# A change to a kernel

A Trainium2 kernel in raw Bass. Each change is traced through the code before it is run; then its result is given, and at the end why.

## The inputs

From the reference program:

~~~python
kernel_name = 'mk_prb_d1_jaxref_r4_b363d1'
_drawn_inputs = setup_inputs
def setup_inputs(seed: int=0):
    np.random.seed(seed)
    _w = jnp.asarray
    def _L0_attn_setup():
        import jax, jax.numpy as jnp
        import numpy as np
        BSZ, L, D, N = (2, 512, 256, 16)
        key = jax.random.key(seed)
        ks = jax.random.split(key, 6)
        x = jax.random.normal(ks[0], (BSZ, L, D), dtype=jnp.float32)
        A = -0.5 - 0.5 * jax.random.uniform(ks[1], (D, N), dtype=jnp.float32)
        s = 1.0 / np.sqrt(D)
        W_delta = jax.random.normal(ks[2], (D, D), dtype=jnp.float32) * s
        delta_bias = jnp.zeros((D,), dtype=jnp.float32)
        W_B = jax.random.normal(ks[3], (D * N, D), dtype=jnp.float32) * s
        W_C = jax.random.normal(ks[4], (D * N, D), dtype=jnp.float32) * s
        return {'x': x, 'A': A, 'W_delta': W_delta, 'delta_bias': delta_bias, 'W_B': W_B, 'W_C': W_C}
    _L0_attn_in = _L0_attn_setup()
    def _L0_ffn_setup():
        import jax, jax.numpy as jnp
        import numpy as np
        E = 8
        K = 2
        D = 256
        P = 1024
        key = jax.random.key(seed)
        ks = jax.random.split(key, 8)
        s = lambda fan_in: 1.0 / np.sqrt(fan_in)
        x = jax.random.normal(ks[0], (2, 512, D), dtype=jnp.float32)
        W1 = jax.random.normal(ks[1], (E, D, P), dtype=jnp.float32) * s(D)
        b1 = jax.random.normal(ks[2], (E, P), dtype=jnp.float32) * 0.01
        W2 = jax.random.normal(ks[3], (E, P, D), dtype=jnp.float32) * s(P)
        b2 = jax.random.normal(ks[4], (E, D), dtype=jnp.float32) * 0.01
        Wr = jax.random.normal(ks[5], (D, E), dtype=jnp.float32) * s(D)
        br = jax.random.normal(ks[6], (E,), dtype=jnp.float32) * 0.01
        return {'x': x, 'W1': W1, 'b1': b1, 'W2': W2, 'b2': b2, 'Wr': Wr, 'br': br}
    _L0_ffn_in = _L0_ffn_setup()
    _d = {'L0_attn_x': _L0_attn_in['x'], 'L0_attn_A': _L0_attn_in['A'], 'L0_attn_W_delta': _L0_attn_in['W_delta'], 'L0_attn_delta_bias': _L0_attn_in['delta_bias'], 'L0_attn_W_B': _L0_attn_in['W_B'], 'L0_attn_W_C': _L0_attn_in['W_C'], 'L0_ffn_W1': _L0_ffn_in['W1'], 'L0_ffn_b1': _L0_ffn_in['b1'], 'L0_ffn_W2': _L0_ffn_in['W2'], 'L0_ffn_b2': _L0_ffn_in['b2'], 'L0_ffn_Wr': _L0_ffn_in['Wr'], 'L0_ffn_br': _L0_ffn_in['br']}
    _x0 = _d['L0_attn_x']
    _d['L0_attn_x'] = jax.random.normal(jax.random.fold_in(jax.random.key(seed), 1), (2, 2048, 256), dtype=_x0.dtype)
    del _x0
    return _d
def setup_inputs(seed=0):
    import zlib
    import numpy as np
    out = dict(_drawn_inputs(seed))
    spreads = {'L0_attn_delta_bias': (0.0, 0.1)}
    factors = {'L0_ffn_b1': 38.052, 'L0_ffn_b2': 25.632, 'L0_ffn_br': 5.714}
    for name, (base, spread) in spreads.items():
        noise = np.random.default_rng([zlib.crc32(name.encode()), seed]).standard_normal(out[name].shape)
        drawn = base * np.exp(spread * noise) if base else spread * noise
        out[name] = jnp.asarray(drawn.astype(out[name].dtype))
    for name, factor in factors.items():
        out[name] = (out[name] * factor).astype(out[name].dtype)
    return out
~~~

## The kernel

This version passes the check below. Parts that the changes do not touch are left out, as marked.

~~~python
from contextlib import ExitStack
import concourse.bass as bass
import concourse.mybir as mybir
from concourse.alu_op_type import AluOpType as ALU
F32 = mybir.dt.float32
F16 = mybir.dt.float16
I32 = mybir.dt.int32
U32 = mybir.dt.uint32
ACT = mybir.ActivationFunctionType
AX = mybir.AxisListType
P = 128
B, L, D = 2, 2048, 256
T = B * L
N = 16
E = 8
F = 1024
KC = D // P
FC = F // P
NT = T // P
CH = 512
CT = CH // P
NCH = T // CH
RCH = L // CH
EPS = 1e-5
WSCALE = 64.0
BT = 256
BS = BT // P
NBLK = 2 * T // BT + E - 1
NSLOT = NBLK * BT
MAXB = T // BT
BIG = 3.0e38
TILES = KC * N
PIECE = 1024
NPIECE = 4
class Chain:
    def __init__(self, eng, sem):
        self.eng, self.sem, self.n = eng, sem, 0
# ... lines 38 to 44 left out
        for kc in range(KC):
# ... lines 46 to 51 left out
def softplus_parts(nc, act, keep, src, z_ready, z_count, chain, chain_at, taken, ln_done):
    act.wait_ge(z_ready, z_count)
    for hf in range(KC):
        bias = keep["dbias"][:, hf:hf + 1]
        nc.scalar.activation(keep["zt"][:, hf], src[hf][:], ACT.Abs, scale=1.0 / WSCALE, bias=bias).then_inc(chain, 1)
        ins = nc.scalar.activation(keep["rel"][:, hf], src[hf][:], ACT.Relu, scale=1.0 / WSCALE, bias=bias)
        if taken is not None:
            ins.then_inc(taken, 1)
    act.wait_ge(chain, chain_at + KC)
    nc.scalar.activation(keep["zt"][:], keep["zt"][:], ACT.Exp, scale=-1.0).then_inc(chain, 1)
    act.wait_ge(chain, chain_at + (KC + 1))
    nc.scalar.activation(keep["zt"][:], keep["zt"][:], ACT.Ln, bias=1.0).then_inc(ln_done, 1)
def prologue(nc, io, keep, banks, ctx):
    def sb(name, shape, dt):
        return ctx.enter_context(nc.sbuf_tensor(name, shape, dt))
    def sem(name):
        return ctx.enter_context(nc.semaphore(name))
    GN = 2
    GW = GN * D
    NG = N // GN
    stB, stC = (keep["yall"][:, m:m + 2].rearrange("p a b c -> p (a b c)").rearrange(
        "p (r c m) -> p r c m", r=2, c=KC) for m in (0, 2))
    xall = keep["xall"]
    xcur = sb("xcur", [P, 2, CT, D], F32)
    stWd = sb("stWd", [P, KC, D], F32)
    Wd = keep["Wd"]
# ... lines 78 to 82 left out
    rstd = sb("rstd", [P, NT], F32)
    va = sb("va", [P, NT], F32)
    vb = sb("vb", [P, NT], F32)
    ident = keep["ident"]
    ones = sb("ones", [P, P], F16)
    tri = sb("tri", [P, P], F16)
    rev = sb("rev", [P, E], F32)
# ... lines 90 to 93 left out
    zero = keep["yall"][:, NCH - 1, 0, 0:D]
# ... lines 95 to 97 left out
    XP = 4
    x_in = [sem(f"x_in{k}") for k in range(XP)]
    consts = sem("consts")
# ... lines 101 to 109 left out
    var_ready = sem("var_ready")
    std_ready = sem("std_ready")
    xn_ready = sem("xn_ready")
    xn_kept = sem("xn_kept")
    c_scaled = sem("c_scaled")
    xt_ready = sem("xt_ready")
    xt_hi = sem("xt_hi")
    xt_lo = sem("xt_lo")
    gap_ready = sem("gap_ready")
    gap_exp = sem("gap_exp")
    cnt_ready = sem("cnt_ready")
# ... lines 121 to 128 left out
    WB = keep["WB"][:].rearrange("p h c n d -> p h c (n d)")
    WC = keep["WC"][:].rearrange("p h c n d -> p h c (n d)")
    xT = keep["xT"]
    def router_sb(name):
        return sb(name, [P, NT, E], F32)
# ... lines 134 to 136 left out
    M = sb("M", [P, E, NT], F32)
    cs = sb("cs", [P, E, NT], F32)
    rowc = sb("rowc", [P, E], F16)
    before = sb("before", [P, E], F32)
# ... lines 141 to 146 left out
    ebf = sb("ebf", [P, NBLK], F32)
    def xt_at(part, kc, i, par, lo=0, n=CH):
        return xT[:, bass.ds(i * 2 + par, 1), part, kc, lo:lo + n].squeeze(1)
    block = ctx.enter_context(nc.Block())
    @block.sync
    def _(sp):
        for k in range(XP):
            tiles = slice(k * NT // XP, (k + 1) * NT // XP)
            sp.dma_start(xall[:, tiles, :], io["x_tok"][:, tiles, :]).then_inc(x_in[k], 16)
        sp.dma_start(stWd[:], io["WdT"].rearrange("(c p) m -> p c m", p=P)).then_inc(small_in, 16)
        sp.dma_start(stWr[:], io["Wr"].rearrange("(c p) m -> p c m", p=P)).then_inc(small_in, 16)
        sp.dma_start(brb[:], io["br"].partition_broadcast(P)).then_inc(small_in, 16)
        sp.dma_start(keep["A"][:], io["A"].rearrange("(h p) n -> p h n", p=P)).then_inc(small_in, 16)
        sp.dma_start(keep["dbias"][:], io["dbias"]).then_inc(small_in, 16)
        with sp.Fori(0, NG // 2) as i:
            for par in range(2):
                sp.wait_ge(b_lo, i * 2 + (par + 1))
                sp.wait_ge(c_lo, i * 2 + (par + 1))
                at = i * (2 * GW) + par * GW
                sp.dma_start(stB[:, par], wb_v[:, :, bass.ds(at, GW)]).then_inc(wgrp_in[par], 16)
                sp.dma_start(stC[:, par], wc_v[:, :, bass.ds(at, GW)]).then_inc(wgrp_in[par], 16)
        sp.wait_ge(zero_set, 1)
        sp.dma_start(io["xs"].rearrange("(p r) d -> p r d", p=P),
                     zero.unsqueeze(1).broadcast_to([P, NSLOT // P, D])).then_inc(keep["zeros_out"], 16)
    @block.gpsimd
    def _(pool):
        pool.sem_inc(c_lo, 2)
        nc.gpsimd.memset(zero, 0.0).then_inc(zero_set, 1)
        nc.gpsimd.memset(ident[:], 0.0)
        nc.gpsimd.memset(tri[:], 1.0)
        nc.gpsimd.memset(ones[:], 1.0)
        nc.gpsimd.memset(wscale[:], WSCALE)
        nc.gpsimd.memset(one_r[:], 1.0).then_inc(consts, 1)
        pool.wait_ge(consts, 1)
        nc.gpsimd.affine_select(out=ident[:], in_=ident[:], compare_op=ALU.not_equal, fill=1.0, base=0,
                                pattern=[[-1, P]], channel_multiplier=1)
        nc.gpsimd.affine_select(out=tri[:], in_=tri[:], compare_op=ALU.is_gt, fill=0.0, base=0,
                                pattern=[[1, P]], channel_multiplier=-1)
        nc.gpsimd.iota(rev[:], pattern=[[-1, E]], base=E, channel_multiplier=0,
                       allow_small_or_imprecise_dtypes=True)
        nc.gpsimd.iota(thr[:], pattern=[[BT, MAXB]], base=0, channel_multiplier=0,
                       allow_small_or_imprecise_dtypes=True)
        nc.gpsimd.iota(blk[:], pattern=[[1, NBLK]], base=0, channel_multiplier=0,
                       allow_small_or_imprecise_dtypes=True).then_inc(consts, 1)
        with pool.Fori(0, NG // 2) as i:
            for par in range(2):
                pool.wait_ge(c_hi, i * 2 + (par + 1))
                nc.gpsimd.tensor_tensor(stC[:, par], stC[:, par],
                                        wscale[:].unsqueeze(2).broadcast_to(list(stC[:, par].shape)),
                                        ALU.mult).then_inc(c_scaled, 1)
                pool.wait_ge(c_scaled, i * 2 + (par + 1))
                at = i * (2 * GW) + par * GW
                nc.gpsimd.tensor_tensor(WC[:, 1, :, bass.ds(at, GW)], stC[:, par], WC[:, 0, :, bass.ds(at, GW)],
                                        ALU.subtract).then_inc(c_lo, 1)
        pool.wait_ge(ln_ready, 1)
        nc.gpsimd.tensor_tensor(dcur[:, 0], rel[:, 0], zt[:, 0], ALU.add).then_inc(delta_ready, 1)
        pool.wait_ge(delta_ready, 1)
    @block.scalar
    def _(act):
        act.wait_ge(small_in, 80)
        nc.scalar.activation(stWd[:], stWd[:], ACT.Copy, scale=WSCALE).then_inc(act_chain, 1)
        nc.scalar.activation(stWr[:], stWr[:], ACT.Copy, scale=WSCALE).then_inc(act_chain, 1)
        act.wait_ge(act_chain, 2)
        nc.scalar.activation(Wd[:, 0], stWd[:], ACT.Copy).then_inc(wd_hi, 1)
        nc.scalar.activation(Wr[:, 0], stWr[:], ACT.Copy).then_inc(wd_hi, 1)
        act.wait_ge(var_ready, 1)
        nc.scalar.activation(va[:], vb[:], ACT.Sqrt).then_inc(std_ready, 1)
        def weight_group(i, par):
            at = i * (2 * GW) + par * GW
            act.wait_ge(wgrp_in[par], i * 32 + 32)
            nc.scalar.activation(WB[:, 0, :, bass.ds(at, GW)], stB[:, par], ACT.Copy, scale=WSCALE).then_inc(b_hi, 1)
            nc.scalar.activation(WC[:, 0, :, bass.ds(at, GW)], stC[:, par], ACT.Copy, scale=WSCALE).then_inc(c_hi, 1)
        with act.Fori(0, NCH // 2) as i:
            for par in range(2):
                weight_group(i, par)
                for kc in range(KC):
                    act.wait_ge(xt_ready, i * (2 * KC) + ((par + 2) * KC + kc + 1))
                    nc.scalar.activation(xt_at(0, kc, i, par), banks[par * KC + kc][:], ACT.Copy).then_inc(xt_hi, 1)
        softplus_parts(nc, act, keep, banks[4:6], z_ready, 1, z_chain, 0, None, ln_ready)
        act.wait_ge(gap_ready, 1)
        nc.scalar.activation(keep["w"][:, 1, :], keep["w"][:, 0, :], ACT.Exp).then_inc(gap_exp, 1)
    @block.vector
    def _(dve):
        v = nc.vector
        dve.sem_inc(xn_kept, 2)
        dve.sem_inc(b_lo, 2)
        dve.sem_inc(xt_lo, 2 * KC)
        for k in range(XP):
            dve.wait_ge(x_in[k], 16)
            with dve.Fori(k * NT // XP // 4, (k + 1) * NT // XP // 4) as i:
                for q in range(4):
                    one = bass.ds(i * 4 + q, 1)
                    v.bn_stats(stats[:, one, :].rearrange("p a b -> p (a b)"),
                               xall[:, one, :].rearrange("p a b -> p (a b)")).then_inc(stat_chain, 1)
        ch = Chain(dve, stat_chain)
        ch.n = NT
# ... lines 243 to 259 left out
        v.reciprocal(keep["rA"][:], keep["A"][:])
        v.tensor_tensor(Wd[:, 1], stWd[:], Wd[:, 0], ALU.subtract).then_inc(wd_lo, 1)
        v.tensor_tensor(Wr[:, 1], stWr[:], Wr[:, 0], ALU.subtract).then_inc(wd_lo, 1)
        with dve.Fori(0, NCH // 2) as i:
            for par in range(2):
                dve.wait_ge(xn_kept, i * 2 + (par + 1))
                dve.wait_ge(xt_ready, i * (2 * KC) + KC * (par + 1))
                for q in range(CT):
                    t = i * (2 * CT) + (par * CT + q)
                    ins = v.tensor_scalar(xcur[:, par, q, :], xall[:, bass.ds(t, 1), :].rearrange("p a b -> p (a b)"),
                                          mean[:, bass.ds(t, 1)], rstd[:, bass.ds(t, 1)],
                                          ALU.subtract, ALU.mult)
                ins.then_inc(xn_ready, 1)
                dve.wait_ge(xn_ready, i * 2 + (par + 1))
                v.tensor_scalar(xall[:, bass.ds(i * (2 * CT) + par * CT, CT), :], xcur[:, par], 1.0, None,
                                ALU.mult).then_inc(xn_kept, 1)
            for par in range(2):
                at = i * (2 * GW) + par * GW
                dve.wait_ge(b_hi, i * 2 + (par + 1))
                v.scalar_tensor_tensor(WB[:, 1, :, bass.ds(at, GW)], stB[:, par], WSCALE, WB[:, 0, :, bass.ds(at, GW)],
                                       ALU.mult, ALU.subtract).then_inc(b_lo, 1)
                for kc in range(KC):
                    dve.wait_ge(xt_hi, i * (2 * KC) + (par * KC + kc + 1))
                    v.tensor_tensor(xt_at(1, kc, i, par), banks[par * KC + kc][:], xt_at(0, kc, i, par),
                                    ALU.subtract).then_inc(xt_lo, 1)
        dve.wait_ge(sc_ready, NCH)
        dve.wait_ge(consts, 2)
        def per_token(ap):
            return ap.unsqueeze(2).broadcast_to([P, NT, E])
        def per_expert(ap):
            return ap.unsqueeze(1).broadcast_to([P, NT, E])
        sc_ps = banks[6][:, 0:NT * E].rearrange("p (i e) -> p i e", e=E)
# ... lines 292 to 333 left out
    @block.tensor
    def _(pe):
        mm = nc.tensor.matmul
        pe.sem_inc(xt_ready, 2 * KC)
        pe.wait_ge(consts, 2)
        pe.wait_ge(wd_lo, 2)
        with pe.Fori(0, NCH // 2) as i:
            for par in range(2):
                pe.wait_ge(xn_ready, i * 2 + par + 1)
                pe.wait_ge(xt_lo, i * (2 * KC) + KC * (par + 1))
                for kc in range(KC):
                    for q in range(CT):
                        ins = nc.tensor.transpose(banks[par * KC + kc][:, q * P:(q + 1) * P],
                                                  xcur[:, par, q, kc * P:(kc + 1) * P], ident[:])
                    ins.then_inc(xt_ready, 1)
            for par in range(2):
                at = i * (2 * CH) + par * CH
                pe.wait_ge(xt_lo, i * (2 * KC) + (par + 3) * KC)
                for q in range(CT):
                    n = 0
                    for kc in range(KC):
                        for a, b in ((0, 0), (0, 1), (1, 0), (1, 1)):
                            n += 1
                            ins = mm(banks[6][:, bass.ds(i * (2 * CT * E) + (par * CT + q) * E, E)],
                                     xt_at(a, kc, i, par, q * P, P), Wr[:, b, kc, :],
                                     start=(n == 1), stop=(n == 4 * KC))
                ins.then_inc(sc_ready, 1)
        project_z(nc, keep, banks[4:6], 0, z_ready)
        pe.wait_ge(cnt_ready, 1)
        mm(banks[7][:, 0:E], tri[:], rowc[:], start=True, stop=True)
        mm(banks[7][:, E:2 * E], ones[:], rowc[:], start=True, stop=True).then_inc(cnt_sum, 1)
def scan_phase(nc, io, keep, banks, ctx, row):
    split_weights, combine = row == 0, row == 1
    def sb(name, shape, dt):
        return ctx.enter_context(nc.sbuf_tensor(f"{name}_{row}", shape, dt))
    def sem(name):
        return ctx.enter_context(nc.semaphore(f"{name}_{row}"))
    AR = 4
# ... lines 372 to 396 left out
    U_CR, UX_CR, H_CR, HC_CR, ACC_CR, ST_CR, D_CR = 2, 1, AR, 2, 1, AR, 1
    ACCS = TILES - KC
    Z_AT, Z_LOG, D_NEXT, D_HERE = 3, 6, 20, 2
# ... lines 400 to 424 left out
    STEPS = 2 * CT
    def tile(s):
        return s // N, s % N
# ... lines 428 to 443 left out
    def add_x(eng, ops, c, g, last, done):
        eng.wait_ge(xres_in[g], c * 16 + 16)
        eng.wait_ge(o_step, group_at(c, g, last) * STEPS + 2 * STEPS)
        ops.tensor_tensor(ob[:, g], ob[:, g], xres[:, g], ALU.add).then_inc(done, 1)
    PIECES = E * NPIECE // RCH
    EPC = E // RCH
    STRIDE = 3
# ... lines 451 to 457 left out
    def _(sp):
        if split_weights:
            with sp.Fori(0, RCH) as c:
                for k in range(PIECES):
                    par = k % 2
                    ex = c * EPC + k // NPIECE
                    pc = k % NPIECE
                    sp.wait_ge(p_lo, c * PIECES + (k + 1))
                    if pc < KC:
                        src = io["W1"][bass.ds(ex, 1), pc * P:(pc + 1) * P, :].rearrange("a p f -> p (a f)")
                        sp.dma_start(wst[:, par, :], src).then_inc(piece_in[par], 16)
                    else:
                        fc = (pc - KC) * (FC // 2)
                        src = io["W2"][bass.ds(ex, 1), fc * P:(fc + FC // 2) * P, :]\
                            .rearrange("a (c p) d -> p (a c) d", p=P)
                        sp.dma_start(wst[:, par, :].rearrange("p (c d) -> p c d", d=D), src).then_inc(piece_in[par], 16)
                    if k >= 1:
                        store_piece(sp, c, k - 1)
                store_piece(sp, c, PIECES - 1)
            for par in range(2):
                sp.wait_ge(piece_out[par], (RCH * PIECES // 2 + 1) * 16)
        def body(c, last):
            order = (1, 0) if last else (0, 1)
            for g in order:
                sp.wait_ge(o_ready, c * 2 + (g + 1))
                sp.dma_start(xres[:, g], io["x_tok"][:, group_tiles(c, g, last), :]).then_inc(xres_in[g], 16)
            for g in order:
                if last and g == 0:
                    sp.wait_ge(closing_ready, 1)
                else:
                    sp.wait_ge(o_ready, group_at(c, g, last) + 3)
                sp.dma_start(io["out_tok"][:, group_tiles(c, g, last), :], ob[:, g]).then_inc(out_sent[g], 16)
        if combine:
            chunks(sp, body)
            for g in range(2):
                sp.wait_ge(out_sent[g], (RCH + 1) * 16)
    @block.scalar
    def _(act):
        act.sem_inc(state_saved, ST_CR)
        if split_weights:
            act.wait_ge(keep["zeros_out"], 16)
        act.sem_inc(z_taken, KC)
        def save_state(c, s):
            act.wait_ge(h_done, c * TILES + (s + 1 + H_CR))
            nc.scalar.activation(state[:, s:s + 1], hb[:, s % AR, CH - 1:CH], ACT.Copy).then_inc(state_saved, 1)
        def body(c, last):
            for s in range(TILES):
                hf, n = tile(s)
                if n == 0:
                    act.wait_ge(delta_done, c * 2 + (hf + 1))
                act.wait_ge(h_done, c * TILES + (s + 1))
                nc.scalar.activation(aexp[:, s % AR], dcur[:, hf, :], ACT.Exp,
                                     scale=A[:, hf, n:n + 1]).then_inc(a_ready, 1)
                if s >= 3:
                    save_state(c, s - 3)
                if s == Z_LOG and not last:
                    act.wait_ge(delta_done, c * 2 + 2)
                    softplus_parts(nc, act, keep, Ops, z_ready, c + 1, z_chain, c * (KC + 1), z_taken, ln_done)
                if split_weights and s % STRIDE == 1 and s // STRIDE < PIECES:
                    k = s // STRIDE
                    par = k % 2
                    act.wait_ge(piece_in[par], (c * (PIECES // 2) + (k // 2 + 1)) * 16)
                    nc.scalar.activation(wst[:, par, :], wst[:, par, :], ACT.Copy, scale=WSCALE).then_inc(p_scaled, 1)
                    act.wait_ge(piece_out[par], (c * (PIECES // 2) + (k // 2 + 1)) * 16)
                    act.wait_ge(p_scaled, c * PIECES + (k + 1))
                    nc.scalar.activation(whl[:, par, 0, :], wst[:, par, :], ACT.Copy).then_inc(p_hi, 1)
                if combine and s in (5, 19) and not (last and s == 5):
                    take_y(c, s // 19, last)
            for s in range(TILES - 3, TILES):
                save_state(c, s)
            if last:
                take_y(c, 0, last)
        def take_y(c, g, last):
            act.wait_ge(acc_done, (c + (1 if last and g == 0 else 0)) * ACCS + 1)
            act.wait_ge(turned, group_at(c, g, last) + 1)
            nc.scalar.activation(ycur[:, g], yall[:, bass.ds(group_chunk(c, g, last), 1)].squeeze(1), ACT.Copy,
                                 scale=1.0 / (WSCALE * WSCALE)).then_inc(ycur_done, 1)
        chunks(act, body)
    @block.gpsimd
    def _(pool):
        pool.sem_inc(ux_done, UX_CR)
        pool.sem_inc(delta_done, D_CR)
        if split_weights:
            pool.sem_inc(p_lo, 2)
            pool.sem_inc(piece_out[0], 16)
            pool.sem_inc(piece_out[1], 16)
            pool.wait_ge(keep["zeros_out"], 16)
        if combine:
            pool.sem_inc(out_sent[0], 16)
            pool.sem_inc(out_sent[1], 16)
            pool.sem_inc(o_ready, 2)
        def body(c, last, scatter=()):
            pool.wait_ge(ux_done, c * TILES + 1)
            nc.gpsimd.tensor_tensor(x32[:], chunk(xT, c)[:, 0], chunk(xT, c)[:, 1], ALU.add).then_inc(x32_done, 1)
            pool.wait_ge(x32_done, c + 1)
            if combine:
                pool.wait_ge(o_ready, c * 2 + 2)
                for g in range(2):
                    ins = nc.gpsimd.tensor_copy(sidx[:, g], keep["slot"][:, :, group_tiles(c, g, last)])
                ins.then_inc(idx_done, 1)
                pool.wait_ge(idx_done, c + 1)
            for s in range(TILES):
                hf, n = tile(s)
                pool.wait_ge(u_done, c * TILES + (s + 1 + U_CR))
                pool.wait_ge(h_done, c * TILES + (s + AR - 1))
                nc.gpsimd.tensor_tensor(uxb[:, s % 2], ub[:, s % 2], x32[:, hf], ALU.mult).then_inc(ux_done, 1)
                if s == D_HERE:
                    pool.wait_ge(a_ready, c * TILES + 1)
                    nc.gpsimd.tensor_tensor(dcur[:, 1], rel[:, 1], zt[:, 1], ALU.add).then_inc(delta_done, 1)
                if s == D_NEXT and not last:
                    pool.wait_ge(a_ready, c * TILES + N)
                    pool.wait_ge(ln_done, c + 1)
                    nc.gpsimd.tensor_tensor(dcur[:, 0], rel[:, 0], zt[:, 0], ALU.add).then_inc(delta_done, 1)
                if split_weights and s % STRIDE == 2 and s // STRIDE < PIECES:
                    k = s // STRIDE
                    par = k % 2
                    pool.wait_ge(p_hi, c * PIECES + (k + 1))
                    nc.gpsimd.tensor_tensor(whl[:, par, 1, :], wst[:, par, :], whl[:, par, 0, :],
                                            ALU.subtract).then_inc(p_lo, 1)
                for i, k in scatter[s // 2:s // 2 + 1] if s % 2 == 0 else ():
                    nc.gpsimd.indirect_dma_start(
                        out=io["xs"], out_offset=bass.IndirectOffsetOnAxis(keep["slot"][:, k, i:i + 1], 0),
                        in_=keep["xall"][:, i, :], in_offset=None).then_inc(keep["scattered"], 16)
                if combine and s == 19 and not last:
                    add_x(pool, nc.gpsimd, c, 0, last, o_ready)
                if combine and s == 31:
                    add_x(pool, nc.gpsimd, c, 1, last, o_ready)
                if combine and s < 4 * CT:
                    g, q, k = s // (2 * CT), s % (2 * CT) // 2, s % 2
                    nc.gpsimd.indirect_dma_start(
                        out=gat[:, g, q, k, :], out_offset=None, in_=io["ys"],
                        in_offset=bass.IndirectOffsetOnAxis(sidx[:, g, k, q:q + 1], 0)).then_inc(gathered[g], 16)
        if split_weights:
            todo = [(i, k) for i in range(NT) for k in range(2)]
            for c in range(RCH):
                body(c, False, todo[c * len(todo) // RCH:(c + 1) * len(todo) // RCH])
            pool.wait_ge(keep["scattered"], len(todo) * 16)
        else:
            chunks(pool, body)
# ... lines 597 to 670 left out
    def _(pe):
        mm = nc.tensor.matmul
        if combine:
            pe.sem_inc(turned, 2)
        def project(bank, W, c, s, done):
            hf, n = tile(s)
            k = 0
            for kc in range(KC):
                for a, b in ((0, 0), (0, 1), (1, 0)):
                    k += 1
                    ins = mm(bank[:], W[:, a, kc, n, hf * P:(hf + 1) * P], chunk(xT, c)[:, b, kc, :],
                             start=(k == 1), stop=(k == 3 * KC))
            ins.then_inc(done, 1)
        def project_c(c, s):
            pe.wait_ge(hc_done, c * TILES + (s + 1))
            project(Cps[s % 2], WC, c, s, C_ready)
        def turn(c, g, last):
            pe.wait_ge(ycur_done, group_at(c, g, last) + 1)
            pe.wait_ge(o_step, group_at(c, g, last) * STEPS + CT)
            pe.wait_ge(z_taken, (c + (0 if last else 1)) * KC + KC)
            for q in range(CT):
                for hf in range(KC):
                    col = q % 2 * D + hf * P
                    ins = nc.tensor.transpose(Ops[q // 2][:, col:col + P], ycur[:, g, hf, q * P:(q + 1) * P],
                                              keep["ident"][:])
            ins.then_inc(turned, 1)
        def body(c, last):
            for s in range(TILES):
                pe.wait_ge(u_done, c * TILES + (s + 1))
                project(Bps[s % 2], WB, c, s, B_ready)
                if s >= 1:
                    project_c(c, s - 1)
                if s == Z_AT and not last:
                    if combine:
                        pe.wait_ge(o_step, c * (2 * STEPS) + CT)
                    pe.wait_ge(z_taken, c * KC + KC)
                    project_z(nc, keep, Ops, c + (row * RCH + 1), z_ready)
                if combine and s == 8 and not last:
                    turn(c, 0, last)
                if combine and s == 21:
                    turn(c, 1, last)
            project_c(c, TILES - 1)
            if last:
                turn(c, 0, last)
        chunks(pe, body)
def expert_phase(nc, io, keep, banks, ctx):
    def sb(name, shape, dt):
        return ctx.enter_context(nc.sbuf_tensor(name, shape, dt))
    def sem(name):
        return ctx.enter_context(nc.semaphore(name))
# ... lines 721 to 723 left out
    w2 = sb("w2", [P, 2, 2, 2, FC // 2, D], F16)
    b1 = sb("b1", [P, 2, FC], F32)
    b2 = sb("b2", [P, 2, D], F32)
    xb = sb("xb", [P, 2, BS, D], F32)
    xbt = sb("xbt", [P, 2, 2, KC, BT], F16)
    h32 = sb("h32", [P, FC, BT], F32)
    yo = sb("yo", [P, 2, BS, D], F32)
    Hps, Tps, Yps = banks[0:4], banks[4:6], banks[6:8]
# ... lines 732 to 735 left out
    T_done = sem("T_done")
    H_done = sem("H_done")
    Y_done = sem("Y_done")
    xhi_done = sem("xhi_done")
    xlo_done = sem("xlo_done")
    gelu_done = sem("gelu_done")
    hhi_done = sem("hhi_done")
    hlo_done = sem("hlo_done")
    y_taken = sem("y_taken")
    PAIRS = FC // 2
# ... lines 746 to 749 left out
    def _(sp):
        def load_slots(b, par):
            sp.wait_ge(T_done, b + 1)
            sp.dma_start(xb[:, par], xs_v[:, bass.ds(b, 1)].rearrange("p b s d -> p (b s) d")).then_inc(xb_in[par], 16)
        def load_w1(b, par):
            ex = sp.value_load(keep["eblk"][0:1, bass.ds(b, 1)], min_val=0, max_val=E - 1)
            sp.wait_ge(H_done, b * PAIRS + PAIRS)
            sp.wait_ge(gelu_done, b * FC + FC)
            sp.dma_start(w1[:, par], io["wsplit"][bass.ds(ex, 1), :, 0:KC].rearrange("a p c h f -> p (a c) h f"))\
                .then_inc(w1_in[par], 16)
            sp.dma_start(b1[:, par], io["b1"][bass.ds(ex, 1)].rearrange("a p c -> p (a c)")).then_inc(w1_in[par], 16)
        def store(b, par):
            sp.wait_ge(y_taken, b + (1 + 2))
            sp.dma_start(ys_v[:, bass.ds(b, 1)].rearrange("p b s d -> p (b s) d"), yo[:, par]).then_inc(y_out[par], 16)
        sp.sem_inc(y_out[0], 16)
        sp.sem_inc(y_out[1], 16)
        sp.wait_ge(keep["scattered"], 2 * NT * 16)
        load_slots(0, 0)
        load_w1(0, 0)
        load_slots(1, 1)
        load_w1(1, 1)
        load_slots(2, 0)
        load_w1(2, 0)
        load_slots(3, 1)
        with sp.Fori(0, (NBLK - 5) // 2) as i:
            for m in range(2):
                load_w1(i * 2 + (m + 3), (m + 1) % 2)
                load_slots(i * 2 + (m + 4), m)
                store(i * 2 + m, m)
        load_w1(NBLK - 2, 1)
        load_slots(NBLK - 1, 0)
        store(NBLK - 5, 0)
        load_w1(NBLK - 1, 0)
        for b in range(NBLK - 4, NBLK):
            store(b, b % 2)
        sp.wait_ge(y_out[0], (NBLK // 2 + 2) * 16)
        sp.wait_ge(y_out[1], (NBLK // 2 + 1) * 16)
    @block.gpsimd
    def _(pool):
        def load(b, par):
            ex = pool.value_load(keep["eblk"][0:1, bass.ds(b, 1)], min_val=0, max_val=E - 1)
            pool.wait_ge(y_taken, b + 1)
            pool.dma_start(w2[:, par].rearrange("p c h f d -> p c h (f d)"),
                           io["wsplit"][bass.ds(ex, 1), :, KC:NPIECE].rearrange("a p c h f -> p (a c) h f"))\
                .then_inc(w2_in[par], 16)
            pool.dma_start(b2[:, par], io["b2"][bass.ds(ex, 1), :].broadcast_to([P, D])).then_inc(w2_in[par], 16)
        pool.wait_ge(w1_in[0], 32)
        with pool.Fori(0, NBLK // 2) as i:
            for par in range(2):
                load(i * 2 + par, par)
        load(NBLK - 1, 0)
    @block.tensor
    def _(pe):
        mm = nc.tensor.matmul
        pe.sem_inc(T_done, 2)
        pe.sem_inc(H_done, 2 * PAIRS)
        pe.sem_inc(Y_done, 2)
        def turn(b, par, half):
            pe.wait_ge(xb_in[par], half * 16 + 16)
            pe.wait_ge(xlo_done, b + 1)
            for kc in range(KC):
                for s in range(BS):
                    ins = nc.tensor.transpose(Tps[par][:, kc * BT + s * P:kc * BT + (s + 1) * P],
                                              xb[:, par, s, kc * P:(kc + 1) * P], keep["ident"][:])
            ins.then_inc(T_done, 1)
        def hidden(b, par, half):
            pe.wait_ge(xlo_done, b + 1 + 2)
            pe.wait_ge(w1_in[par], half * 32 + 32)
            for fc in range(FC):
                if fc % 2 == 0:
                    pe.wait_ge(gelu_done, b * FC + (FC + fc + 2))
                k = 0
                for kc in range(KC):
                    for a, c in ((0, 0), (0, 1), (1, 0)):
                        k += 1
                        ins = mm(Hps[fc // 2][:, fc % 2 * BT:(fc % 2 + 1) * BT], w1[:, par, kc, a, fc * P:(fc + 1) * P],
                                 xbt[:, par, c, kc, :], start=(k == 1), stop=(k == 3 * KC))
                if fc % 2 == 1:
                    ins.then_inc(H_done, 1)
        def down(b, par, half):
            pe.wait_ge(w2_in[par], half * 32 + 32)
            pe.wait_ge(y_taken, b + 1)
            pe.wait_ge(hlo_done, b * 2 + 2 + 4)
            for s in range(BS):
                k = 0
                for fc in range(FC):
                    for a, c in ((0, 0), (0, 1), (1, 0)):
                        k += 1
                        ins = mm(Yps[par][:, s * D:(s + 1) * D], hs[:, par, a, fc, s * P:(s + 1) * P],
                                 w2[:, par, fc // (FC // 2), c, fc % (FC // 2), :],
                                 start=(k == 1), stop=(k == 3 * FC))
            ins.then_inc(Y_done, 1)
        turn(0, 0, 0)
        hidden(0, 0, 0)
        turn(1, 1, 0)
        with pe.Fori(0, NBLK // 2 - 1) as i:
            hidden(i * 2 + 1, 1, i)
            turn(i * 2 + 2, 0, i + 1)
            down(i * 2, 0, i)
            hidden(i * 2 + 2, 0, i + 1)
            turn(i * 2 + 3, 1, i + 1)
            down(i * 2 + 1, 1, i)
        hidden(NBLK - 2, 1, NBLK // 2 - 1)
        turn(NBLK - 1, 0, NBLK // 2)
        down(NBLK - 3, 0, NBLK // 2 - 1)
        hidden(NBLK - 1, 0, NBLK // 2)
        down(NBLK - 2, 1, NBLK // 2 - 1)
        down(NBLK - 1, 0, NBLK // 2)
    @block.scalar
    def _(act):
        act.sem_inc(gelu_done, 2 * FC)
        def x_high(b, par):
            act.wait_ge(T_done, b + 1 + 2)
            act.wait_ge(H_done, b * PAIRS + PAIRS)
            nc.scalar.activation(xbt[:, par, 0].rearrange("p c s -> p (c s)"), Tps[par][:], ACT.Copy).then_inc(xhi_done, 1)
        def gelus(b, par, half):
            act.wait_ge(w1_in[par], half * 32 + 32)
            for fc in range(FC):
                if fc % 2 == 0:
                    act.wait_ge(H_done, b * PAIRS + (fc // 2 + 1 + 2 * PAIRS))
                if fc % (FC // 2) == 0:
                    act.wait_ge(hlo_done, b * 2 + (fc // (FC // 2) + 1 + 2))
                nc.scalar.activation(h32[:, fc, :], Hps[fc // 2][:, fc % 2 * BT:(fc % 2 + 1) * BT],
                                     ACT.Gelu_apprx_tanh, bias=b1[:, par, fc:fc + 1],
                                     scale=1.0 / WSCALE).then_inc(gelu_done, 1)
        x_high(0, 0)
        with act.Fori(0, NBLK // 2) as i:
            gelus(i * 2, 0, i)
            x_high(i * 2 + 1, 1)
            gelus(i * 2 + 1, 1, i)
            x_high(i * 2 + 2, 0)
        gelus(NBLK - 1, 0, NBLK // 2)
    @block.vector
    def _(dve):
        v = nc.vector
        dve.sem_inc(xlo_done, 2)
        dve.sem_inc(hlo_done, 4)
        dve.sem_inc(y_taken, 2)
        def x_low(b, par):
            dve.wait_ge(xhi_done, b + 1)
            v.tensor_tensor(xbt[:, par, 1].rearrange("p c s -> p (c s)"), Tps[par][:],
                            xbt[:, par, 0].rearrange("p c s -> p (c s)"), ALU.subtract).then_inc(xlo_done, 1)
        def split_h(b, par):
            dve.wait_ge(Y_done, b + 1)
            for q in range(2):
                fs = slice(q * (FC // 2), (q + 1) * (FC // 2))
                dve.wait_ge(gelu_done, b * FC + ((q + 1) * (FC // 2) + 2 * FC))
                v.tensor_copy(hs[:, par, 0, fs, :], h32[:, fs, :]).then_inc(hhi_done, 1)
                dve.wait_ge(hhi_done, b * 2 + (q + 1))
                v.tensor_tensor(hs[:, par, 1, fs, :], h32[:, fs, :], hs[:, par, 0, fs, :],
                                ALU.subtract).then_inc(hlo_done, 1)
        def take_y(b, par, half):
            dve.wait_ge(Y_done, b + 1 + 2)
            dve.wait_ge(y_out[par], half * 16 + 16)
            v.scalar_tensor_tensor(yo[:, par], Yps[par][:].rearrange("p (s d) -> p s d", d=D), 1.0 / WSCALE,
                                   b2[:, par].unsqueeze(1).broadcast_to([P, BS, D]), ALU.mult,
                                   ALU.add).then_inc(y_taken, 1)
        x_low(0, 0)
        split_h(0, 0)
        x_low(1, 1)
        with dve.Fori(0, NBLK // 2 - 1) as i:
            split_h(i * 2 + 1, 1)
            x_low(i * 2 + 2, 0)
            take_y(i * 2, 0, i)
            split_h(i * 2 + 2, 0)
            x_low(i * 2 + 3, 1)
            take_y(i * 2 + 1, 1, i)
        split_h(NBLK - 2, 1)
        x_low(NBLK - 1, 0)
        take_y(NBLK - 3, 0, NBLK // 2 - 1)
        split_h(NBLK - 1, 0)
        take_y(NBLK - 2, 1, NBLK // 2 - 1)
        take_y(NBLK - 1, 0, NBLK // 2)
def program(nc, io):
    io["xs"] = nc.dram_tensor("xs", [NSLOT, D], F32).ap()
    io["ys"] = nc.dram_tensor("ys", [NSLOT, D], F32).ap()
    io["wsplit"] = nc.dram_tensor("wsplit", [E, P, NPIECE, 2, PIECE], F16).ap()
    io["x_tok"] = io["x"].rearrange("b (i p) d -> p (b i) d", p=P)
    io["out_tok"] = io["out"].rearrange("b (i p) d -> p (b i) d", p=P)
    with ExitStack() as ctx:
        keep = {}
        def kp(name, shape, dt):
            keep[name] = ctx.enter_context(nc.sbuf_tensor(f"k_{name}", shape, dt))
# ... lines 933 to 941 left out
        kp("rA", [P, KC, N], F32)
        kp("dbias", [P, KC], F32)
        kp("ident", [P, P], F32)
        kp("w", [P, 2, NT], F32)
        kp("slot", [P, 2, NT], U32)
        kp("eblk", [P, NBLK], I32)
        keep["scattered"] = ctx.enter_context(nc.semaphore("scattered"))
        keep["zeros_out"] = ctx.enter_context(nc.semaphore("zeros_out"))
        banks = [ctx.enter_context(nc.psum_tensor(f"bank{i}", [P, 512], F32)) for i in range(8)]
        with ExitStack() as rows:
            keep["xall"] = rows.enter_context(nc.sbuf_tensor("xall", [P, NT, D], F32))
            with ExitStack() as c1:
                prologue(nc, io, keep, banks, c1)
            with ExitStack() as c1:
# ... lines 956 to 960 left out
def kernel(**inputs):
# ... lines 962 to 981 left out
    io = {k: nc.dram_tensor(f"in_{k}", v.shape, mybir.dt.from_np(v.dtype), kind="ExternalInput").ap()
          for k, v in arrays.items()}
    io["out"] = nc.dram_tensor("out", (B, L, D), F32, kind="ExternalOutput").ap()
# ... lines 985 to 988 left out
~~~

## The check

Each version is built for the chip and then run in the instruction-level simulator with its race detector on. The run must end, and the outputs must be finite and agree with the reference within bounds. A version can fail by a data race, a semaphore race, a deadlock, NaN or inf, wrong values, a read of memory that it has not written, or a refusal by the build. The simulator fills memory that was never written with NaN and refuses most reads of bytes that still belong to an earlier tile.

## Change 1, to the kernel above

~~~diff
--- before.py
+++ after.py
@@ -71,7 +71,8 @@
     NG = N // GN
     stB, stC = (keep["yall"][:, m:m + 2].rearrange("p a b c -> p (a b c)").rearrange(
         "p (r c m) -> p r c m", r=2, c=KC) for m in (0, 2))
-    xall = keep["xall"]
+    rows = keep["rows"]
+    xall = keep["x"]
     xcur = sb("xcur", [P, 2, CT, D], F32)
     stWd = sb("stWd", [P, KC, D], F32)
     Wd = keep["Wd"]
@@ -83,7 +84,7 @@
     rstd = sb("rstd", [P, NT], F32)
     va = sb("va", [P, NT], F32)
     vb = sb("vb", [P, NT], F32)
-    ident = keep["ident"]
+    ident, ident16 = keep["ident"], keep["ident16"]
     ones = sb("ones", [P, P], F16)
     tri = sb("tri", [P, P], F16)
     rev = sb("rev", [P, E], F32)
@@ -110,11 +111,11 @@
     var_ready = sem("var_ready")
     std_ready = sem("std_ready")
     xn_ready = sem("xn_ready")
-    xn_kept = sem("xn_kept")
+    row_hi = sem("row_hi")
+    row_lo = sem("row_lo")
     c_scaled = sem("c_scaled")
     xt_ready = sem("xt_ready")
-    xt_hi = sem("xt_hi")
-    xt_lo = sem("xt_lo")
+    xt_done = [sem("xt_done_act"), sem("xt_done_dve")]
     gap_ready = sem("gap_ready")
     gap_exp = sem("gap_exp")
     cnt_ready = sem("cnt_ready")
@@ -147,6 +148,10 @@
     ebf = sb("ebf", [P, NBLK], F32)
     def xt_at(part, kc, i, par, lo=0, n=CH):
         return xT[:, bass.ds(i * 2 + par, 1), part, kc, lo:lo + n].squeeze(1)
+    def row_at(part, i, par):
+        return rows[:, bass.ds(i * (2 * CT) + par * CT, CT), part, :]
+    def turned_parts(par, kc):
+        return banks[par * KC + kc][:].bitcast(F16).rearrange("p (b t) -> p b t", b=2)
     block = ctx.enter_context(nc.Block())
     @block.sync
     def _(sp):
@@ -167,7 +172,7 @@
                 sp.dma_start(stC[:, par], wc_v[:, :, bass.ds(at, GW)]).then_inc(wgrp_in[par], 16)
         sp.wait_ge(zero_set, 1)
         sp.dma_start(io["xs"].rearrange("(p r) d -> p r d", p=P),
-                     zero.unsqueeze(1).broadcast_to([P, NSLOT // P, D])).then_inc(keep["zeros_out"], 16)
+                     zero.bitcast(F16).unsqueeze(1).broadcast_to([P, NSLOT // P, 2 * D])).then_inc(keep["zeros_out"], 16)
     @block.gpsimd
     def _(pool):
         pool.sem_inc(c_lo, 2)
@@ -188,6 +193,8 @@
                        allow_small_or_imprecise_dtypes=True)
         nc.gpsimd.iota(blk[:], pattern=[[1, NBLK]], base=0, channel_multiplier=0,
                        allow_small_or_imprecise_dtypes=True).then_inc(consts, 1)
+        pool.wait_ge(consts, 2)
+        nc.gpsimd.tensor_copy(ident16[:], ident[:]).then_inc(consts, 1)
         with pool.Fori(0, NG // 2) as i:
             for par in range(2):
                 pool.wait_ge(c_hi, i * 2 + (par + 1))
@@ -216,21 +223,25 @@
             act.wait_ge(wgrp_in[par], i * 32 + 32)
             nc.scalar.activation(WB[:, 0, :, bass.ds(at, GW)], stB[:, par], ACT.Copy, scale=WSCALE).then_inc(b_hi, 1)
             nc.scalar.activation(WC[:, 0, :, bass.ds(at, GW)], stC[:, par], ACT.Copy, scale=WSCALE).then_inc(c_hi, 1)
+        act.sem_inc(xt_done[0], 2)
         with act.Fori(0, NCH // 2) as i:
             for par in range(2):
+                act.wait_ge(xn_ready, i * 2 + (par + 1))
+                nc.scalar.activation(row_at(0, i, par), xcur[:, par], ACT.Copy).then_inc(row_hi, 1)
+            for par in range(2):
                 weight_group(i, par)
-                for kc in range(KC):
-                    act.wait_ge(xt_ready, i * (2 * KC) + ((par + 2) * KC + kc + 1))
-                    nc.scalar.activation(xt_at(0, kc, i, par), banks[par * KC + kc][:], ACT.Copy).then_inc(xt_hi, 1)
+            for par in range(2):
+                act.wait_ge(xt_ready, i * (2 * KC) + (par * KC + 1))
+                nc.scalar.activation(xt_at(slice(0, 2), 0, i, par), turned_parts(par, 0), ACT.Copy).then_inc(xt_done[0], 1)
         softplus_parts(nc, act, keep, banks[4:6], z_ready, 1, z_chain, 0, None, ln_ready)
         act.wait_ge(gap_ready, 1)
         nc.scalar.activation(keep["w"][:, 1, :], keep["w"][:, 0, :], ACT.Exp).then_inc(gap_exp, 1)
     @block.vector
     def _(dve):
         v = nc.vector
-        dve.sem_inc(xn_kept, 2)
+        dve.sem_inc(row_lo, 2)
         dve.sem_inc(b_lo, 2)
-        dve.sem_inc(xt_lo, 2 * KC)
+        dve.sem_inc(xt_done[1], 2)
         for k in range(XP):
             dve.wait_ge(x_in[k], 16)
             with dve.Fori(k * NT // XP // 4, (k + 1) * NT // XP // 4) as i:
@@ -262,26 +273,25 @@
         v.tensor_tensor(Wr[:, 1], stWr[:], Wr[:, 0], ALU.subtract).then_inc(wd_lo, 1)
         with dve.Fori(0, NCH // 2) as i:
             for par in range(2):
-                dve.wait_ge(xn_kept, i * 2 + (par + 1))
-                dve.wait_ge(xt_ready, i * (2 * KC) + KC * (par + 1))
+                dve.wait_ge(row_lo, i * 2 + (par + 1))
                 for q in range(CT):
                     t = i * (2 * CT) + (par * CT + q)
                     ins = v.tensor_scalar(xcur[:, par, q, :], xall[:, bass.ds(t, 1), :].rearrange("p a b -> p (a b)"),
                                           mean[:, bass.ds(t, 1)], rstd[:, bass.ds(t, 1)],
                                           ALU.subtract, ALU.mult)
                 ins.then_inc(xn_ready, 1)
-                dve.wait_ge(xn_ready, i * 2 + (par + 1))
-                v.tensor_scalar(xall[:, bass.ds(i * (2 * CT) + par * CT, CT), :], xcur[:, par], 1.0, None,
-                                ALU.mult).then_inc(xn_kept, 1)
+            for par in range(2):
+                dve.wait_ge(row_hi, i * 2 + (par + 1))
+                v.tensor_tensor(row_at(1, i, par), xcur[:, par], row_at(0, i, par), ALU.subtract).then_inc(row_lo, 1)
             for par in range(2):
                 at = i * (2 * GW) + par * GW
                 dve.wait_ge(b_hi, i * 2 + (par + 1))
                 v.scalar_tensor_tensor(WB[:, 1, :, bass.ds(at, GW)], stB[:, par], WSCALE, WB[:, 0, :, bass.ds(at, GW)],
                                        ALU.mult, ALU.subtract).then_inc(b_lo, 1)
-                for kc in range(KC):
-                    dve.wait_ge(xt_hi, i * (2 * KC) + (par * KC + kc + 1))
-                    v.tensor_tensor(xt_at(1, kc, i, par), banks[par * KC + kc][:], xt_at(0, kc, i, par),
-                                    ALU.subtract).then_inc(xt_lo, 1)
+            for par in range(2):
+                dve.wait_ge(xt_ready, i * (2 * KC) + (par * KC + 2))
+                v.tensor_scalar(xt_at(slice(0, 2), 1, i, par), turned_parts(par, 1), 1.0, None,
+                                ALU.mult).then_inc(xt_done[1], 1)
         dve.wait_ge(sc_ready, NCH)
         dve.wait_ge(consts, 2)
         def per_token(ap):
@@ -334,21 +344,23 @@
     @block.tensor
     def _(pe):
         mm = nc.tensor.matmul
-        pe.sem_inc(xt_ready, 2 * KC)
-        pe.wait_ge(consts, 2)
+        pe.wait_ge(consts, 3)
         pe.wait_ge(wd_lo, 2)
         with pe.Fori(0, NCH // 2) as i:
             for par in range(2):
-                pe.wait_ge(xn_ready, i * 2 + par + 1)
-                pe.wait_ge(xt_lo, i * (2 * KC) + KC * (par + 1))
+                pe.wait_ge(row_lo, i * 2 + (par + 1 + 2))
+                for done in xt_done:
+                    pe.wait_ge(done, i * 2 + (par + 1))
                 for kc in range(KC):
-                    for q in range(CT):
-                        ins = nc.tensor.transpose(banks[par * KC + kc][:, q * P:(q + 1) * P],
-                                                  xcur[:, par, q, kc * P:(kc + 1) * P], ident[:])
+                    for b in range(2):
+                        for q in range(CT):
+                            t = bass.ds(i * (2 * CT) + (par * CT + q), 1)
+                            ins = nc.tensor.transpose(turned_parts(par, kc)[:, b, q * P:(q + 1) * P],
+                                                      rows[:, t, b, kc * P:(kc + 1) * P].squeeze(1), ident16[:])
                     ins.then_inc(xt_ready, 1)
             for par in range(2):
-                at = i * (2 * CH) + par * CH
-                pe.wait_ge(xt_lo, i * (2 * KC) + (par + 3) * KC)
+                for done in xt_done:
+                    pe.wait_ge(done, i * 2 + (par + 1 + 2))
                 for q in range(CT):
                     n = 0
                     for kc in range(KC):
@@ -577,7 +589,7 @@
                 for i, k in scatter[s // 2:s // 2 + 1] if s % 2 == 0 else ():
                     nc.gpsimd.indirect_dma_start(
                         out=io["xs"], out_offset=bass.IndirectOffsetOnAxis(keep["slot"][:, k, i:i + 1], 0),
-                        in_=keep["xall"][:, i, :], in_offset=None).then_inc(keep["scattered"], 16)
+                        in_=keep["rows"][:, i].rearrange("p a d -> p (a d)"), in_offset=None).then_inc(keep["scattered"], 16)
                 if combine and s == 19 and not last:
                     add_x(pool, nc.gpsimd, c, 0, last, o_ready)
                 if combine and s == 31:
@@ -724,7 +736,7 @@
     w2 = sb("w2", [P, 2, 2, 2, FC // 2, D], F16)
     b1 = sb("b1", [P, 2, FC], F32)
     b2 = sb("b2", [P, 2, D], F32)
-    xb = sb("xb", [P, 2, BS, D], F32)
+    xb = sb("xb", [P, 2, BS, 2 * D], F16)
     xbt = sb("xbt", [P, 2, 2, KC, BT], F16)
     h32 = sb("h32", [P, FC, BT], F32)
     yo = sb("yo", [P, 2, BS, D], F32)
@@ -736,8 +748,7 @@
     T_done = sem("T_done")
     H_done = sem("H_done")
     Y_done = sem("Y_done")
-    xhi_done = sem("xhi_done")
-    xlo_done = sem("xlo_done")
+    xbt_done = sem("xbt_done")
     gelu_done = sem("gelu_done")
     hhi_done = sem("hhi_done")
     hlo_done = sem("hlo_done")
@@ -806,14 +817,15 @@
         pe.sem_inc(Y_done, 2)
         def turn(b, par, half):
             pe.wait_ge(xb_in[par], half * 16 + 16)
-            pe.wait_ge(xlo_done, b + 1)
-            for kc in range(KC):
-                for s in range(BS):
-                    ins = nc.tensor.transpose(Tps[par][:, kc * BT + s * P:kc * BT + (s + 1) * P],
-                                              xb[:, par, s, kc * P:(kc + 1) * P], keep["ident"][:])
+            pe.wait_ge(xbt_done, b + 1)
+            for a in range(2):
+                for kc in range(KC):
+                    for s in range(BS):
+                        ins = nc.tensor.transpose(Tps[par][:].bitcast(F16)[:, bass.ds(((a * KC + kc) * BS + s) * P, P)],
+                                                  xb[:, par, s, bass.ds((a * KC + kc) * P, P)], keep["ident16"][:])
             ins.then_inc(T_done, 1)
         def hidden(b, par, half):
-            pe.wait_ge(xlo_done, b + 1 + 2)
+            pe.wait_ge(xbt_done, b + 1 + 2)
             pe.wait_ge(w1_in[par], half * 32 + 32)
             for fc in range(FC):
                 if fc % 2 == 0:
@@ -858,10 +870,12 @@
     @block.scalar
     def _(act):
         act.sem_inc(gelu_done, 2 * FC)
-        def x_high(b, par):
+        act.sem_inc(xbt_done, 2)
+        def take_x(b, par):
             act.wait_ge(T_done, b + 1 + 2)
             act.wait_ge(H_done, b * PAIRS + PAIRS)
-            nc.scalar.activation(xbt[:, par, 0].rearrange("p c s -> p (c s)"), Tps[par][:], ACT.Copy).then_inc(xhi_done, 1)
+            nc.scalar.activation(xbt[:, par].rearrange("p a c s -> p (a c s)"), Tps[par][:].bitcast(F16),
+                                 ACT.Copy).then_inc(xbt_done, 1)
         def gelus(b, par, half):
             act.wait_ge(w1_in[par], half * 32 + 32)
             for fc in range(FC):
@@ -872,23 +886,18 @@
                 nc.scalar.activation(h32[:, fc, :], Hps[fc // 2][:, fc % 2 * BT:(fc % 2 + 1) * BT],
                                      ACT.Gelu_apprx_tanh, bias=b1[:, par, fc:fc + 1],
                                      scale=1.0 / WSCALE).then_inc(gelu_done, 1)
-        x_high(0, 0)
+        take_x(0, 0)
         with act.Fori(0, NBLK // 2) as i:
             gelus(i * 2, 0, i)
-            x_high(i * 2 + 1, 1)
+            take_x(i * 2 + 1, 1)
             gelus(i * 2 + 1, 1, i)
-            x_high(i * 2 + 2, 0)
+            take_x(i * 2 + 2, 0)
         gelus(NBLK - 1, 0, NBLK // 2)
     @block.vector
     def _(dve):
         v = nc.vector
-        dve.sem_inc(xlo_done, 2)
         dve.sem_inc(hlo_done, 4)
         dve.sem_inc(y_taken, 2)
-        def x_low(b, par):
-            dve.wait_ge(xhi_done, b + 1)
-            v.tensor_tensor(xbt[:, par, 1].rearrange("p c s -> p (c s)"), Tps[par][:],
-                            xbt[:, par, 0].rearrange("p c s -> p (c s)"), ALU.subtract).then_inc(xlo_done, 1)
         def split_h(b, par):
             dve.wait_ge(Y_done, b + 1)
             for q in range(2):
@@ -904,24 +913,19 @@
             v.scalar_tensor_tensor(yo[:, par], Yps[par][:].rearrange("p (s d) -> p s d", d=D), 1.0 / WSCALE,
                                    b2[:, par].unsqueeze(1).broadcast_to([P, BS, D]), ALU.mult,
                                    ALU.add).then_inc(y_taken, 1)
-        x_low(0, 0)
         split_h(0, 0)
-        x_low(1, 1)
         with dve.Fori(0, NBLK // 2 - 1) as i:
             split_h(i * 2 + 1, 1)
-            x_low(i * 2 + 2, 0)
             take_y(i * 2, 0, i)
             split_h(i * 2 + 2, 0)
-            x_low(i * 2 + 3, 1)
             take_y(i * 2 + 1, 1, i)
         split_h(NBLK - 2, 1)
-        x_low(NBLK - 1, 0)
         take_y(NBLK - 3, 0, NBLK // 2 - 1)
         split_h(NBLK - 1, 0)
         take_y(NBLK - 2, 1, NBLK // 2 - 1)
         take_y(NBLK - 1, 0, NBLK // 2)
 def program(nc, io):
-    io["xs"] = nc.dram_tensor("xs", [NSLOT, D], F32).ap()
+    io["xs"] = nc.dram_tensor("xs", [NSLOT, 2 * D], F16).ap()
     io["ys"] = nc.dram_tensor("ys", [NSLOT, D], F32).ap()
     io["wsplit"] = nc.dram_tensor("wsplit", [E, P, NPIECE, 2, PIECE], F16).ap()
     io["x_tok"] = io["x"].rearrange("b (i p) d -> p (b i) d", p=P)
@@ -942,14 +946,16 @@
         kp("rA", [P, KC, N], F32)
         kp("dbias", [P, KC], F32)
         kp("ident", [P, P], F32)
+        kp("ident16", [P, P], F16)
         kp("w", [P, 2, NT], F32)
         kp("slot", [P, 2, NT], U32)
         kp("eblk", [P, NBLK], I32)
         keep["scattered"] = ctx.enter_context(nc.semaphore("scattered"))
         keep["zeros_out"] = ctx.enter_context(nc.semaphore("zeros_out"))
         banks = [ctx.enter_context(nc.psum_tensor(f"bank{i}", [P, 512], F32)) for i in range(8)]
-        with ExitStack() as rows:
-            keep["xall"] = rows.enter_context(nc.sbuf_tensor("xall", [P, NT, D], F32))
+        with ExitStack() as rows_ctx:
+            keep["x"] = rows_ctx.enter_context(nc.sbuf_tensor("xrows", [P, NT, D], F32))
+            keep["rows"] = keep["x"][:].bitcast(F16).rearrange("p t (a d) -> p t a d", a=2)
             with ExitStack() as c1:
                 prologue(nc, io, keep, banks, c1)
             with ExitStack() as c1:
~~~

### Trace

1. Hunks in order.
 - Names: `rows` and `xall = keep["x"]` in the prologue; `ident16` beside `ident`.
 - Semaphores: `xn_kept`, `xt_hi`, `xt_lo` go; `row_hi`, `row_lo`, `xt_done[0..1]` come.
 - Helpers `row_at` (4 tiles, one fp16 half) and `turned_parts` (banks 0-3 seen as [P, 2, 512] fp16).
 - Zero store to `xs` viewed as fp16; Pool adds the `ident16` copy, `consts` reaches 3.
 - ACT loop: `row_hi` writes, weight groups, then kc 0 evacuation. DVE loop: `xcur`, `row_lo` writes, B split, kc 1 evacuation. PE loop: fp16 transposes of `rows`.
 - Scatter source becomes `rows`; `xs` becomes [9984, 512] fp16.
 - Expert phase: `xb` fp16, transposes into `Tps` as fp16, `take_x` on ACT, `xbt_done`; DVE `x_low` goes.
 - Allocation: `ident16`, `xrows`, and the view `keep["rows"]`.

2. Does the view cover the right bytes? `keep["x"][:].bitcast(F16)` turns [P, 32, 256] fp32 into [P, 32, 512] fp16, and `(a d)` with a=2 gives d=256. A token tile has 1024 bytes: high half in the first 512, low half in the second. These are the same bytes that the fp32 `xall` tile holds, so the WAR between fp32 reads and fp16 writes has to be followed.

3. WAR on the row bytes. DVE reads `xall` tile t four times per par and the last one does `ins.then_inc(xn_ready, 1)`; Vector is a strict FIFO, so the earlier three are covered. ACT does `act.wait_ge(xn_ready, i * 2 + (par + 1))` before writing `row_at(0, i, par)`. Trip 0, par 0: needs 1, tiles 0-3. Trip 3, par 1: needs 8, tiles 28-31. While ACT writes par 0, DVE may read par 1's tiles, which are other bytes. The earlier `bn_stats` reads precede these on DVE's own queue. Later trips read only tiles not yet overwritten.

4. Can `xcur[:, par]` be overwritten early? Readers are ACT (high) and DVE (low). `row_lo` has credit 2; DVE trip i waits for 2i+par+1. In trip 1, par 0 needs 3, given by trip 0's par 0 low write. That write waited for `row_hi` 1, so ACT's read had ended too. Trip 3, par 1 needs 8 = 2 + 6: trip 2's par 1. PE no longer reads `xcur`, so the removed `xt_ready` wait on DVE protected nothing that remains.

5. Removed `dve.wait_ge(xn_ready, ...)`: the low subtraction reads `xcur` on the engine that wrote it, and the Trainium skill says that a same-engine read after write needs a semaphore. Here `dve.wait_ge(row_hi, i * 2 + (par + 1))` stands before it, and `row_hi` is raised by an ACT instruction that waited for `xn_ready`. The chain carries it. The same wait orders the read of `row_at(0, ...)`.

6. PE transposes. `pe.wait_ge(row_lo, i * 2 + (par + 1 + 2))`: trip 0, par 0 needs 3 = credit 2 + the first low write, which implies the high write. Bank reuse: each `xt_done` has credit 2 and PE waits for 2i+par+1; trip 1, par 0 needs 3, the evacuation of trip 0, par 0 on each engine. ACT alone reads kc 0's banks (0, 2), DVE alone kc 1's (1, 3), so two readers never share a bank.

7. Evacuation waits. PE raises `xt_ready` per kc with no credit now. After par 0 kc 0 it is 4i+1; ACT waits for `i * 4 + par * 2 + 1`, DVE for `+ 2`. Trip 3, par 1: 15 and 16, the final count being 16. ACT can read bank 0 while PE writes bank 1: different banks. Both outputs are `xt_at(slice(0, 2), kc, ...)`, [P, 2, 512] against [P, 2, 512], and the parts match `b`.

8. Is a two-byte PSUM transpose legal? Input, identity and output are fp16; the skill's PSUM page has transposes write the input dtype, in pairs that need unit step, even length and a 4-byte start. Each run is 128 elements at a multiple of 128 elements, 256 bytes. One bank holds 1024 fp16, and the last run ends at 1024. ACT and DVE read fp16 from PSUM at aligned addresses and write only SBUF. Nothing accumulates there. The register offset is on a PE operand, as `xt_at` already has in the scores.

9. Scores wait for both `xt_done` at 2i+par+3, so all four part/kc blocks are present. `banks[6]` use is unaltered.

10. Does the new engine order close a cycle? Trip 0: DVE's two `xcur` need only credit; ACT high; DVE low; PE transposes. ACT's weight groups need `wgrp_in`, whose first two loads use credits of `b_lo` and `c_lo`; then `b_hi` releases DVE, and both evacuate. Trip 1's load needs `b_lo` 3, produced by DVE in trip 0 before its evacuation, and `c_lo` from Pool, which needs only `c_hi`. ACT's trip 1 `xn_ready` 3 comes from DVE after its trip 0 evacuation, itself waiting only on PE. PE's scores wait on both evacuations and precede no demand of the same trip. No cycle.

11. `ident16`: the copy follows `pool.wait_ge(consts, 2)`, after both selects, and raises 3; PE waits for 3. Other `consts` waits of 2 still hold. One engine raises it, as with each new semaphore: `row_hi` and `xt_done[0]` by ACT, `row_lo` and `xt_done[1]` by DVE, `xbt_done` by ACT.

12. DRAM rows. `zero` is 256 fp32, 512 fp16 when bitcast, and `[P, 78, 512]` matches 9984 / 128 = 78 rows. Zero bits stay zero. Scatter sends `rows[:, i]` flattened to 512, high then low, to 512-wide rows; `scattered` is unchanged. The definition of `xs_v` is left out, so its rearrangement is not judged; the transfer to `xb[:, par]` fits [P, 2, 512] if d is taken from `xs`.

13. Expert transposes. Input columns (a*2+kc)*128, output ((a*2+kc)*2+s)*128; last output run 896-1023. Flattened `p (a c s)` of `xbt[:, par]` has a stride 512, c 256, s 1, the same order, so one ACT copy of 1024 lands right.

14. `xbt_done`, credit 2. `turn(b)` waits b+1: b=2 needs 3, `take_x(0)`, so `Tps[0]` is free. `hidden(b)` waits b+3. `take_x(b)` keeps `H_done` 4b+4, with credit 8 meaning block b-2 is done before `xbt[par]` is replaced. For b=38, 39+2=41 is reached after 39 copies. `take_x(1)` follows `gelus(0)` on ACT; PE reaches `turn(1)` after `hidden(0)`, which uses GELU credits. `split_h` and `take_y` never depended on `x_low`. No cycle.

15. Values: high is fp16(x), low is fp16(x - high), the split that was formerly made after transposing; identity moves keep it. Finite inputs give finite halves.

16. Space: `ident16` adds 256 bytes per partition; `xb` keeps its bytes (512 × 2 = 256 × 4). Several scan tensors are in left-out lines, so the total cannot be formed. Unseen uses of `keep["xall"]` cannot be judged either; each printed use is renamed.

17. No fault follows from the printed lines. The riskiest access is ACT's fp16 write over the fp32 rows still being normalised; `act.wait_ge(xn_ready, i * 2 + (par + 1))` closes it, and `dve.wait_ge(row_hi, ...)` closes the low half. The remaining doubt is build-side: space and the fp16 view of PSUM. The forecast is a pass.

Verdict before the run: it passes the check (chance of passing: 85 in 100).

### Result

The version passed the check.

## Why change 1 passed

A near version failed with a data race:

~~~text
RaceCondition: Single-core race (core 0)
READ(k_ident) without proper synchronization with prior op WRITE(k_ident) which is Pool instruction #12, but this READ is only synchronized with Pool instructions through #10.
Prior Instruction I-102 :  PL TensorScalarAffineSelect out=[dt.float32@k_ident_set:[[128, 128], [1, 128]]] in=[R[Pool_val_1065353216_103], dt.float32@k_ident_set:[[128, 128], [1, 128]]] base=0 pattern=[[-1, 128]] channel_multiplier=1 compare_op=AluOpType.not_equal fill_value=nan 
Current Instruction I-109 :  PL TensorCopy out=[dt.float16@k_ident16_set:[[128, 128], [1, 128]]] in=[dt.float32@k_ident_set:[[128, 128], [1, 128]]]  update:S[consts]++1
~~~

From that version to this one:

~~~diff
--- before.py
+++ after.py
@@ -194,4 +194,5 @@
         nc.gpsimd.iota(blk[:], pattern=[[1, NBLK]], base=0, channel_multiplier=0,
                        allow_small_or_imprecise_dtypes=True).then_inc(consts, 1)
+        pool.wait_ge(consts, 2)
         nc.gpsimd.tensor_copy(ident16[:], ident[:]).then_inc(consts, 1)
         with pool.Fori(0, NG // 2) as i:
~~~

The place that breaks most easily is Pool's new `nc.gpsimd.tensor_copy(ident16[:], ident[:])`. It reads what `affine_select(out=ident[:], ...)` wrote on the same engine.

The only earlier wait, `pool.wait_ge(consts, 1)`, covers the memsets. The added `pool.wait_ge(consts, 2)` needs the increment on the `blk` iota, which is issued after both selects. Once it is met, the finished identity is what gets copied.

The near version lacks exactly that line. Its message names the pair: the copy (I-109) reads `k_ident`, written by the affine select (I-102), Pool instruction #12, while that read is synchronized only through #10. The deciding rule comes from the message: the checker does not accept Pool program order as ordering the write before the read.

The Trainium skill's GPSIMD page says that consecutive Pool instructions are no barrier between cores, and warns of a read of partitions that a different core wrote. Both operands here start at partition 0, so each core reads its own partitions. The page does not show that the near version would go wrong on a chip; that was not run.

PE's `pe.wait_ge(consts, 3)` then covers the copy, and `xn_ready` and `row_hi` guard the overlaid rows.

The trace in hindsight. The forecast was right. Step 11 decided it by quoting `pool.wait_ge(consts, 2)` and placing the copy "after both selects", though it did not say that dropping the line is a race. Step 17 ranked the row overlay as riskiest; the near run broke elsewhere.

Step 14 is false in "`split_h` and `take_y` never depended on `x_low`". They did indirectly: `hidden` waited on `xlo_done`, `gelus` on `H_done`, `split_h` on `gelu_done`, and `take_y` on `Y_done`. That dependence now runs through `xbt_done`, so the conclusion stands.

The recounted values 15 and 16, 8, 41, 78 and 896-1023 hold. Steps 12 and 16 left `xs_v`, space and unseen `xall` uses open; the pass settles these, and the build's acceptance of fp16 PSUM views, for this check only.

To carry over. When a change adds a Pool compute instruction that reads what an earlier Pool compute instruction wrote, find between them what orders the two, such as a wait on the increment of the producer or of a later Pool compute instruction, a wait on another engine's signal that carries it (the chain of step 5), or an explicit drain; a wait met by earlier instructions does not order that read for the checker.
